# A change to a kernel

A Trainium2 kernel in raw Bass. Each change is traced through the code before it is run; then its result is given, and at the end why.

## The inputs

The reference program's inputs, by name, type and shape:

~~~text
L0_attn_a_x: float32 [2, 2048, 256]
L0_attn_a_Wq: float32 [256, 1024]
L0_attn_a_Wk: float32 [256, 1024]
L0_attn_a_Wv: float32 [256, 1024]
L0_attn_a_Wo: float32 [1024, 256]
L0_attn_a_bo: float32 [256]
L0_attn_b_W_q: float32 [256, 256]
L0_attn_b_W_k: float32 [256, 256]
L0_attn_b_W_v: float32 [256, 256]
L0_attn_b_W_o: float32 [256, 256]
L0_attn_b_log_c: float32 []
L0_attn_b_beta: float32 []
L0_attn_b_attention_bias: float32 []
L0_ffn_W_lin: float32 [256, 256]
L0_ffn_b_lin: float32 [256]
L0_ffn_gate_w: float32 [8, 256]
L0_ffn_left: float32 [8, 256, 4]
L0_ffn_right: float32 [8, 4, 256]
~~~

## The kernel

This version passes the check below. Parts that the changes do not touch are left out, as marked.

~~~python
from contextlib import ExitStack
import concourse.bass as bass
from concourse import mybir
F32 = mybir.dt.float32
F32R = mybir.dt.float32r
BF16 = mybir.dt.bfloat16
U32 = mybir.dt.uint32
ALU = mybir.AluOpType
ACT = mybir.ActivationFunctionType
AX = mybir.AxisListType
P = 128
BATCH, SEQ, D = 2, 2048, 256
TB = SEQ // P
NT = BATCH * TB
KC = D // P
LN_EPS = 1e-5
BANK = 512
class Env:
    pass
def make_env(nc, ctx):
    e = Env()
    e.ctx = ctx
    e.X = ctx.enter_context(nc.sbuf_tensor("X", [P, NT, D], F32))
# ... lines 24 to 30 left out
def stage_load(nc, env, x):
    with ExitStack() as ctx:
# ... lines 33 to 37 left out
        def _(sp):
            for q in range(4):
                sl = slice(q * NT // 4, (q + 1) * NT // 4)
                sp.dma_start(env.X[:, sl, :], xv[:, sl, :]).then_inc(x_loaded, 16)
            sp.wait_ge(x_loaded, 64)
# ... lines 43 to 52 left out
def stage_ln_stats(nc, env, name):
    with ExitStack() as ctx:
# ... lines 55 to 57 left out
        step = env.ctx.enter_context(nc.semaphore(f"{name}_step"))
        var_done = env.ctx.enter_context(nc.semaphore(f"{name}_var_done"))
        std_done = env.ctx.enter_context(nc.semaphore(f"{name}_std_done"))
        block = ctx.enter_context(nc.Block())
        @block.vector
        def _(dve):
            with dve.Fori(0, NT) as t:
                nc.vector.bn_stats(stats[:, bass.ds(t, 1), :].rearrange("p a s -> p (a s)"),
                                   env.X[:, bass.ds(t, 1), :].rearrange("p a d -> p (a d)")).then_inc(stats_done, 1)
            dve.wait_ge(stats_done, NT)
            m0, v0, m1, v1 = (stats[:, :, i] for i in (1, 2, 4, 5))
            nc.vector.tensor_tensor(tmp[:, 0, :], m0, m1, ALU.add).then_inc(step, 1)
            nc.vector.tensor_tensor(tmp[:, 1, :], m0, m1, ALU.subtract).then_inc(step, 1)
            nc.vector.tensor_tensor(tmp[:, 2, :], v0, v1, ALU.add).then_inc(step, 1)
            dve.wait_ge(step, 3)
            nc.vector.tensor_scalar(env.mean[:, :], tmp[:, 0, :], 0.5, None, ALU.mult).then_inc(step, 1)
            nc.vector.tensor_tensor(tmp[:, 3, :], tmp[:, 1, :], tmp[:, 1, :], ALU.mult).then_inc(step, 1)
            dve.wait_ge(step, 5)
            nc.vector.tensor_scalar(tmp[:, 3, :], tmp[:, 3, :], D / 4.0, None, ALU.mult).then_inc(step, 1)
            dve.wait_ge(step, 6)
            nc.vector.tensor_tensor(tmp[:, 0, :], tmp[:, 2, :], tmp[:, 3, :], ALU.add).then_inc(var_done, 1)
            dve.wait_ge(std_done, 1)
            nc.vector.reciprocal(env.rstd[:, :], tmp[:, 1, :]).then_inc(step, 1)
            dve.wait_ge(step, 7)
        @block.scalar
        def _(act):
            act.wait_ge(var_done, 1)
            nc.scalar.activation(tmp[:, 1, :], tmp[:, 0, :], ACT.Sqrt, bias=env.ln_eps[:, 0:1],
                                 scale=1.0 / D).then_inc(std_done, 1)
E, R = 8, 4
NB_OUT = D + E + E * R
def stage_ffn(nc, env, name, w_cat, right_aug, out=None):
    RA = E * R + 1
    with ExitStack() as ctx:
        def sb(n, shape, dt=F32):
            return ctx.enter_context(nc.sbuf_tensor(f"{name}_{n}", shape, dt))
        def sem(n):
            return env.ctx.enter_context(nc.semaphore(f"{name}_{n}"))
        wc = sb("wc", [P, KC, NB_OUT])
        ra = sb("ra", [RA, D])
        iota = sb("iota", [P, E])
        xn = sb("xn", [P, 2, D])
        xnT = sb("xnT", [P, 2, D])
# ... lines 101 to 115 left out
        passed = sem("passed")
        block = ctx.enter_context(nc.Block())
        def ps_xT(j):
            return env.psum[:, j * BANK:j * BANK + D]
        def ps_joint(j, a, b):
            return env.psum[:, (2 + j) * BANK + a:(2 + j) * BANK + b]
        def ps_tlT(j):
            return env.psum[0:RA, (4 + j) * BANK:(4 + j) * BANK + P]
        def tile_of_X(t):
            return env.X[:, bass.ds(t, 1), :].rearrange("p a d -> p (a d)")
        @block.sync
        def _(sp):
            sp.dma_start(wc[:, :, :], w_cat.rearrange("(c p) n -> p c n", p=P)).then_inc(w_loaded, 16)
            sp.dma_start(ra[:, :], right_aug).then_inc(w_loaded, 16)
            if out is not None:
                ov = out.rearrange("(t p) d -> p t d", p=P)
                for q in range(8):
                    n = NT // 8
                    sp.wait_ge(x_added, (q + 1) * n)
                    sp.dma_start(ov[:, q * n:(q + 1) * n, :], env.X[:, q * n:(q + 1) * n, :]).then_inc(stored, 16)
                sp.wait_ge(stored, 16 * 8)
# ... lines 137 to 143 left out
        def _(dve):
            n_chain = [0]
            def link(ins, per_iter, i, k):
                ins.then_inc(chain, 1)
                dve.wait_ge(chain, i * per_iter + k)
                dve.sem_inc(passed, 1)
            def normalize(t, j, first=False):
                if not first:
# ... lines 152 to 157 left out
            def route(t, j):
                dve.wait_ge(joint_done, t + 1)
                nc.vector.reduce_max(nmax[:, j:j + 1], ps_joint(j, D, D + E), AX.X, negate=True).then_inc(max_done, 1)
# ... lines 161 to 171 left out
                nc.vector.tensor_tensor(tl[:, j, 0:E * R].rearrange("p (e r) -> p e r", r=R),
                                        ps_joint(j, D + E, NB_OUT).rearrange("p (e r) -> p e r", r=R),
                                        wgt[:, j, 2, :].unsqueeze(2).to_broadcast([P, E, R]),
                                        ALU.mult).then_inc(tl_done, 1)
            def add(t, j):
                dve.wait_ge(lora_done, t + 1)
                nc.vector.tensor_tensor(tile_of_X(t), ps_joint(j, 0, D), tile_of_X(t), ALU.add).then_inc(x_added, 1)
            for j in range(2):
                nc.vector.tensor_scalar(xn[:, j, :], env.X[:, j, :], env.mean[:, j:j + 1], env.rstd[:, j:j + 1],
                                        ALU.subtract, ALU.mult).then_inc(xn_done, 1)
            with dve.Fori(0, NT // 2 - 1) as pair:
# ... lines 183 to 188 left out
            for j in range(2):
                route(NT - 2 + j, j)
            for j in range(2):
                dve.wait_ge(lora_done, NT - 1 + j)
                nc.vector.tensor_tensor(env.X[:, NT - 2 + j, :], ps_joint(j, 0, D), env.X[:, NT - 2 + j, :],
                                        ALU.add).then_inc(x_added, 1)
            dve.wait_ge(x_added, NT)
        @block.scalar
        def _(act):
# ... lines 198 to 200 left out
            def exps(t, j):
                act.wait_ge(max_done, t + 1)
                nc.scalar.activation(prob[:, j, :], ps_joint(j, D, D + E), ACT.Exp, bias=nmax[:, j:j + 1],
                                     accum_out=zsum[:, j:j + 1]).then_inc(exp_done, 1)
# ... lines 205 to 210 stand in the diff
                    transposed(t + j, j)
                for j in range(2):
                    exps(t + j, j)
                for j in range(2):
                    weighted(t + j, j)
        @block.tensor
        def _(pe):
# ... lines 218 to 231 left out
            def lora(t, j):
                pe.wait_ge(tl_done, t + 1)
                pe.sem_inc(passed, 1)
                nc.tensor.transpose(ps_tlT(j), tl[:, j, :], env.ident[:, :]).then_inc(tlT_done, 1)
                pe.wait_ge(tlT_copied, t + 1)
                nc.tensor.matmul(ps_joint(j, 0, D), tlT[:, j, :], ra[:, :], start=False, stop=True,
# ... lines 238 to 244 left out
            with pe.Fori(1, NT // 2) as pair:
# ... lines 246 to 255 left out
NIB = SEQ // IB
SCALE = DH ** -0.5
NEG = -1e30
def stage_attn_a(nc, env, wqk, wv, wo, bo, slopes):
    UNITS = 2 * TB
    chunks, evacs = [], []
    for u in range(UNITS):
        n = (u // 2 + 1) * P
        chunks.append([(a, min(a + 2 * BANK, n)) for a in range(0, n, 2 * BANK)])
# ... lines 265 to 273 left out
    def count(flags, upto):
        return sum(flags[:upto])
    n_dve = count(on_dve, NEV)
# ... lines 277 to 280 left out
    with ExitStack() as ctx:
        def sb(n, shape, dt=F32):
            return ctx.enter_context(nc.sbuf_tensor(f"a_{n}", shape, dt))
        def sem(n):
            return env.ctx.enter_context(nc.semaphore(f"a_{n}"))
        xn = sb("xn", [P, 4, D])
        xnT = sb("xnT", [P, KC, SEQ])
        wqk_sb = sb("wqk", [P, 2, 2, KC, 2, DH])
        wv_sb = sb("wv", [P, KC, 2 * DH])
        wo_sb = sb("wo", [P, D])
        bo_sb = sb("bo", [P, D])
        slope_sb = sb("slope", [P, HA])
        iota_j = sb("iota_j", [P, SEQ])
        bias = sb("bias", [P, 2, SEQ])
        mask = sb("mask", [P, P], BF16)
        q_st = sb("q_st", [P, 2, SEQ], F32R)
        k_hi = sb("k_hi", [P, 2, SEQ], F32R)
        k_lo = sb("k_lo", [P, 2, SEQ], F32R)
        v_sb = sb("v", [P, TB, 2 * DH])
        srow = sb("srow", [P, ROWS, SEQ])
# ... lines 301 to 313 left out
        scores_done, max_done, nmax_done = sem("scores_done"), sem("max_done"), sem("nmax_done")
        exp_done, zinv_done, zrep_done = sem("exp_done"), sem("zinv_done"), sem("zrep_done")
        probT_done, act_evac, dve_evac = sem("probT_done"), sem("act_evac"), sem("dve_evac")
        zT_done, zT_copied, av_done, oT_done = sem("zT_done"), sem("zT_copied"), sem("av_done"), sem("oT_done")
        op_done, x_added = sem("op_done"), sem("x_added")
        passed = sem("passed")
        block = ctx.enter_context(nc.Block())
        def bank(i, a=0, b=BANK):
            return env.psum[:, i * BANK + a:i * BANK + b]
        def ps_scores(c, width):
            return env.psum[:, (c % 2) * 2 * BANK:(c % 2) * 2 * BANK + width]
        def evacuate(eng, copy, u, g, dve_side):
            h, it = u % 2, u // 2
            il = it % 2
            for i, (a, z) in enumerate(evacs[u]):
# ... lines 329 to 331 left out
                eng.wait_ge(probT_done, g * NEV + e + 1)
                if it % 2 == 0 and i == 0 or (it % 2 == 0 and count(on_dve, e) == count(on_dve, evac0[u]) and dve_side):
                    if it >= 2:
                        eng.wait_ge(av_done, g * NIB + it // 2)
                    else:
                        eng.wait_ge(av_done, g * NIB)
# ... lines 338 to 340 left out
        def _(sp):
            sp.dma_start(bo_sb[:, :], bo.to_broadcast([P, D])).then_inc(consts, 16)
            sp.dma_start(slope_sb[:, :], slopes.to_broadcast([P, HA])).then_inc(consts, 16)
            with sp.Fori(0, BATCH) as b:
                with sp.Fori(0, PAIRS) as hp:
                    g = b * PAIRS + hp
                    sp.wait_ge(proj_done, g * NPROJ)
                    for h in range(2):
                        for c in range(2):
                            sp.dma_start(wqk_sb[:, h, :, :, c, :],
                                         wqk[bass.ds(hp * 2 + h, 1)].rearrange("a p t c d -> p (a t) c d")
                                         ).then_inc(w_loaded, 16)
                    sp.dma_start(wv_sb[:, :, :], wv[bass.ds(hp, 1)].rearrange("a p c d -> p (a c) d")).then_inc(w_loaded, 16)
                    sp.wait_ge(op_done, g * NIB)
                    sp.dma_start(wo_sb[:, :], wo[bass.ds(hp, 1)].rearrange("a p d -> p (a d)")).then_inc(wo_loaded, 16)
        @block.gpsimd
        def _(pool):
            pool.iota(iota_j[:, :], pattern=[[1, SEQ]], base=0, channel_multiplier=0,
# ... lines 359 to 364 left out
        def _(dve):
            dve.wait_ge(consts, 32)
            dve.wait_ge(iota_done, 1)
            with dve.Fori(0, BATCH) as b:
                with dve.Fori(0, TB // 4) as quad:
                    for j in range(4):
                        t = b * TB + quad * 4 + j
                        dve.wait_ge(xT_done, (b * TB + quad * 4) * 1)
                        xt = env.X[:, bass.ds(t, 1), :].rearrange("p a d -> p (a d)")
                        nc.vector.tensor_scalar(xn[:, j, :], xt, env.mean[:, bass.ds(t, 1)],
                                                env.rstd[:, bass.ds(t, 1)], ALU.subtract, ALU.mult).then_inc(xn_done, 1)
                    for j in range(4):
                        t = b * TB + quad * 4 + j
                        xt = env.X[:, bass.ds(t, 1), :].rearrange("p a d -> p (a d)")
                        dve.wait_ge(xn_done, t + 1)
                        nc.vector.tensor_tensor(xt, xt, bo_sb[:, :], ALU.add).then_inc(x_added, 1)
                with dve.Fori(0, PAIRS) as hp:
                    g = b * PAIRS + hp
                    added = b * TB + TB + g * NIB
                    for h in range(2):
                        dve.wait_ge(max_done, g * NCH)
                        nc.vector.tensor_scalar(bias[:, h, :], iota_j[:, :], slope_sb[:, bass.ds(hp * 2 + h, 1)],
                                                -1.0 / SCALE, ALU.mult, ALU.mult).then_inc(bias_done, 1)
                    for v in range(NQK):
                        blk, h, t = v // 4, v // 2 % 2, v % 2
                        cols = slice(blk * BANK, (blk + 1) * BANK)
# ... lines 391 to 399 left out
                    for s in range(STEPS):
                        u = s
                        if u < UNITS:
# ... lines 403 to 407 left out
                            for i, (a, z) in enumerate(chunks[u]):
                                dve.wait_ge(scores_done, g * NCH + chunk0[u] + i + 1)
                                dve.sem_inc(passed, 1)
                                nc.vector.tensor_tensor_reduce(
                                    out=srow[:, row, a:z], in0=ps_scores(chunk0[u] + i, z - a), in1=bias[:, h, a:z],
                                    scale=1.0, scalar=-3e38, op0=ALU.add, op1=ALU.max,
# ... lines 414 to 431 left out
                        for ib in range(NIB):
                            if av_step[ib] + 1 == s:
                                dve.wait_ge(av_done, g * NIB + ib + 1)
# ... lines 435 to 441 left out
                            if op_step[ib] + 1 == s:
                                dve.wait_ge(op_done, g * NIB + ib + 1)
                                dve.wait_ge(x_added, added + ib)
                                xt = env.X[:, bass.ds(b * TB + 2 * ib, 2), :].rearrange("p a d -> p (a d)")
                                nc.vector.tensor_tensor(xt, bank(6 + ib % 2), xt, ALU.add).then_inc(x_added, 1)
                        if 0 <= s - LAG < UNITS:
                            evacuate(dve, nc.vector.tensor_copy, s - LAG, g, True)
# ... lines 449 to 454 stand in the diff
                        k = (b * (TB // 4) + quad) * KC + c
                        act.wait_ge(xT_done, (b * TB + quad * 4 + 4))
                        nc.scalar.activation(xnT[:, c, bass.ds(quad * BANK, BANK)], bank(4 + c), ACT.Copy
                                             ).then_inc(xT_copied, 1)
                with act.Fori(0, PAIRS) as hp:
                    g = b * PAIRS + hp
                    act.wait_ge(av_done, g * NIB)
# ... lines 462 to 465 left out
                    act.wait_ge(scores_done, g * NCH)
                    for v in range(NQK):
                        blk, h, t = v // 4, v // 2 % 2, v % 2
                        cols = slice(blk * BANK, (blk + 1) * BANK)
# ... lines 470 to 472 left out
                    for s in range(STEPS):
                        if 0 <= s - 1 < UNITS:
# ... lines 475 to 477 left out
                            nc.scalar.activation(srow[:, u % ROWS, 0:n], srow[:, u % ROWS, 0:n], ACT.Exp,
                                                 bias=nmax[:, u:u + 1], scale=SCALE,
                                                 accum_out=zsum[:, u:u + 1]).then_inc(exp_done, 1)
                        for ib in range(NIB):
                            if av_step[ib] == s:
                                act.wait_ge(av_done, g * NIB + ib + 1)
                                act.wait_ge(oT_done, g * NIB + ib)
                                nc.scalar.activation(zT[:, :], bank(6 + ib % 2, IB, BANK), ACT.Copy).then_inc(zT_copied, 1)
# ... lines 486 to 488 left out
        def _(pe):
            pe.wait_ge(mask_done, 2)
            with pe.Fori(0, BATCH) as b:
                with pe.Fori(0, TB // 4) as quad:
# ... lines 493 to 500 left out
                pe.sem_inc(passed, 1)
                with pe.Fori(0, PAIRS) as hp:
# ... lines 503 to 512 left out
                    for v in range(NQK):
# ... lines 514 to 518 left out
                        for c in range(KC):
                            last = nc.tensor.matmul(bank((NV + v) % 4),
                                                    wqk_sb[:, h, t, c, :, :].rearrange("p a d -> p (a d)"),
                                                    xnT[:, c, blk * BANK:(blk + 1) * BANK],
# ... lines 523 to 525 left out
                    def scores(u):
                        it, h = u // 2, u % 2
                        rows = slice(it * P, (it + 1) * P)
                        for i, (a, z) in enumerate(chunks[u]):
# ... lines 530 to 532 left out
                            for s0 in range(a, z, BANK):
                                s1 = min(s0 + BANK, z)
                                o = ps_scores(c, 2 * BANK)[:, s0 - a:s1 - a]
# ... lines 536 to 542 left out
                            last.then_inc(scores_done, 1)
                    def transposes(u):
                        pe.wait_ge(exp_done, g * UNITS + u + 1)
                        for i, (a, z) in enumerate(evacs[u]):
                            e = evac0[u] + i
                            p = e - 2
                            if p >= 0:
                                if on_dve[p]:
                                    pe.wait_ge(dve_evac, g * n_dve + count(on_dve, p + 1))
                                else:
                                    pe.wait_ge(act_evac, g * n_act + p + 1 - count(on_dve, p + 1))
# ... lines 554 to 560 left out
                    def product_with_v(ib):
# ... lines 562 to 572 left out
                        pe.wait_ge(dve_evac, g * n_dve + count(on_dve, e))
                        pe.wait_ge(act_evac, g * n_act + e - count(on_dve, e))
# ... lines 575 to 580 left out
                        last.then_inc(av_done, 1)
# ... lines 582 to 600 left out
HB, DB = 16, 16
GUARD = 1e-5
FLOOR = 1e-12
AUG = DB + 2
SPLITS = 7
Q_PARTS, K_PARTS = "hmlhmhl", "hmlmhlh"
KST = SPLITS * AUG
# ... lines 608 to 626 stand in the diff
        w_in = y_ring[:, 3, 0:KC * 3 * D].rearrange("p (c n) -> p c n", c=KC)
        sq = a_ring[:, 0, 0:2 * 3 * D].rearrange("p (j n) -> p j n", j=2)
        osq = y_ring[:, 0:2, :].rearrange("p a n -> p (a n)")
        oT = y_ring[:, 2, 0:2 * D].rearrange("p (j n) -> p j n", j=2)
        wo_sb = y_ring[:, 3, 0:KC * D].rearrange("p (c n) -> p c n", c=KC)
        ra_rep = sb("ra_rep", [P, 2, SEQ])
        qT = sb("qT", [KST, 2, SEQ], BF16)
        kT = sb("kT", [KST, 2, SEQ], BF16)
        v_aug = sb("v_aug", [P, 2, TB, 32])
# ... lines 636 to 638 left out
        arr = sb("arr", [P, 4, TB * HB])
        o_sb = sb("o_sb", [P, BANK])
        zinv = sb("zinv", [P, TB])
        sc = sb("sc", [P, 24])
        NS_Q, E_K, EN_K, CAP_K = range(4)
        tmp = a_ring[:, 0, :].rearrange("p (i n) -> p i n", n=TB * HB)
        nsq = a_ring[:, 1, 0:3 * TB * HB].rearrange("p (i n) -> p i n", n=TB * HB)
        ons = a_ring[:, 2, 0:3 * TB * HB].rearrange("p (i n) -> p i n", n=TB * HB)
        raT = a_ring[:, 3, 0:2 * P].rearrange("p (c k) -> p c k", c=2)
# ... lines 648 to 654 stand in the diff
        block = ctx.enter_context(nc.Block())
        def bank(i, a=0, b=BANK):
            return env.psum[:, i * BANK + a:i * BANK + b]
        def half_ps(j):
            return env.psum[:, j * 2 * BANK:(j + 1) * 2 * BANK]
        (LOGC, BETA, C, SC, NEG_S, SHIFT, XMAX, ONE, MINUS1, C2, NEG_C) = range(11)
        def col(i, n=1):
# ... lines 662 to 677 stand in the diff
                sp.wait_ge(S["ra_stored"], (b + 1) * 16)
                def load_ra(h, j):
                    g = b * HB + h
                    if not (isinstance(h, int) and h < 2):
                        sp.wait_ge(S["scores_read"], (g - 1) * 2 * NCHK)
                    else:
                        sp.wait_ge(S["scores_read"], b * HB * 2 * NCHK)
                    src = ra_scratch[bass.ds(b, 1)].rearrange("a (t h) k -> (a h) t k", h=HB)[bass.ds(h, 1)]
                    sp.dma_start(ra_rep[:, j, :].rearrange("p (t k) -> p t k", k=P), src.to_broadcast([P, TB, P])
                                 ).then_inc(S[f"ra_loaded{j}"], 16)
                load_ra(0, 0)
                load_ra(1, 1)
                with sp.Fori(0, HB // 2 - 1) as i:
                    load_ra(i * 2 + 2, 0)
# ... lines 692 to 697 stand in the diff
            nc.gpsimd.memset(v_aug[:, :, :, :], 0.0).then_inc(S["zeroed"], 1)
# ... lines 699 to 711 stand in the diff
                def of(i):
                    return arr[:, i, :].rearrange("p (t h) -> p t h", h=HB)[:, :, bass.ds(h, 1)]
                def toks(i):
# ... lines 715 to 724 stand in the diff
                step(nc.gpsimd.memset(aug[:, 0, :, DB + 1:AUG], 1.0))
                step(nc.gpsimd.tensor_copy(aug[:, 1, :, 0:DB], toks(1)))
                step(nc.gpsimd.tensor_copy(aug[:, 1, :, DB:DB + 1], of(E_K)))
                step(nc.gpsimd.tensor_copy(aug[:, 1, :, DB + 1:AUG], of(EN_K)))
                sync()
                pool.wait_ge(S["grpT_done"], g * 4)
                pool.sem_inc(S["passed"], 1)
                a2 = aug[:, :, :, :].rearrange("p a t d -> p (a t) d")
                s2 = stack[:, :, :, :, :].rearrange("p a t s d -> p (a t) s d")
                for i in range(3):
                    step(nc.gpsimd.tensor_copy(s2[:, :, i, :], a2))
                    sync()
                    if i < 2:
                        step(nc.gpsimd.tensor_tensor(a2, a2, s2[:, :, i, :], ALU.subtract))
                        sync()
                for i, order in enumerate((Q_PARTS, K_PARTS)):
                    for n_s in range(3, SPLITS):
                        step(nc.gpsimd.tensor_copy(stack[:, i, :, n_s, :], stack[:, i, :, "hml".index(order[n_s]), :]))
# ... lines 743 to 756 stand in the diff
            def link(ins):
                n_chain[0] += 1
                ins.then_inc(S["chain"], 1)
                dve.wait_ge(S["chain"], n_chain[0])
            T = 11
            dve.sem_inc(S["sum_done"], A_RING)
            dve.wait_ge(S["scal_loaded"], 16)
            link(nc.vector.memset(col(ONE), 1.0))
            link(nc.vector.memset(col(MINUS1), -1.0))
# ... lines 766 to 785 left out
            link(nc.vector.tensor_scalar(col(NEG_S), col(T + 3), -1.0, None, ALU.mult))
            link(nc.vector.tensor_scalar(col(SHIFT), col(T + 3), MAX_DIST / 2, None, ALU.mult))
# ... lines 788 to 801 left out
            def t3(x):
                return x.rearrange("p t (h d) -> p t h d", d=DB)
            with dve.Fori(0, BATCH) as b:
                base[0], base[1] = b * FACTORS + n0, 0
                dve.wait_ge(S["x_added"], b * TB)
                for t in range(TB):
                    if t >= 4:
                        dve.wait_ge(S["xT_done"], b * TB + t - 3)
                    nc.vector.tensor_scalar(xn[:, t % 4, :], env.X[:, bass.ds(b * TB + t, 1), :].rearrange("p a d -> p (a d)"),
                                            env.mean[:, bass.ds(b * TB + t, 1)], env.rstd[:, bass.ds(b * TB + t, 1)],
                                            ALU.subtract, ALU.mult).then_inc(S["xn_done"], 1)
                nh = nsq.rearrange("p a (t h) -> p a t h", h=HB)
                for t in range(TB):
                    dve.wait_ge(S["sq_done"], b * TB + t + 1)
                    nc.vector.reduce_sum(nh[:, :, t, :], sq[:, t % 2, :].rearrange("p (a h d) -> p a h d", a=3, d=DB),
                                         AX.X).then_inc(S["nsq_done"], 1)
# ... lines 818 to 838 left out
                for i, f in enumerate((3, 4, 2)):
                    dst = tok[:, i, :, :].rearrange("p t n -> p (t n)").rearrange("p (n d) -> p n d", d=DB)
                    chained(nc.vector.tensor_tensor(dst, dst, tmp[:, f, :].unsqueeze(2).to_broadcast([P, TB * HB, DB]),
                                                    ALU.mult))
                dve.sem_inc(S["factors_done"], 1)
                def root_sum(g, k):
# ... lines 845 to 851 stand in the diff
                    dve.wait_ge(S["sum_done"], g * NCHK + k + 1)
                    for s in range(2):
                        dve.wait_ge(S["scores_done"], g * 2 * NCHK + 2 * k + s + 1)
                        nc.vector.scalar_tensor_tensor(out=a[:, s * HALF:(s + 1) * HALF],
                                                       in0=ra_rep[:, j, s * HALF:(s + 1) * HALF], scalar=cap[:, j, k:k + 1],
                                                       in1=half_ps(s), op0=ALU.min, op1=ALU.mult).then_inc(S["scores_read"], 1)
                def clamp(g, k):
                    a = a_ring[:, slot(A_RING, k), :]
                    dve.wait_ge(S["scores_read"], g * 2 * NCHK + 2 * k + 2)
                    nc.vector.tensor_scalar(a, a, 1.0, 1.0 + GUARD, ALU.add, ALU.max).then_inc(S["a_ready"], 1)
# ... lines 862 to 865 left out
                def out_copy(g):
                    dve.wait_ge(S["av_done"], av((g + 1) * NCHK))
                    dve.wait_ge(S["oT_done"], g)
                    nc.vector.tensor_copy(o_sb[:, :], out_bank(g_par)).then_inc(S["o_copied"], 1)
                def out_scale(g, h):
# ... lines 871 to 873 left out
                    nc.vector.reciprocal(z.unsqueeze(3), o[:, :, :, DB:DB + 1]).then_inc(S["arr_freed"], 1)
                    dve.wait_ge(S["arr_freed"], g + 1)
                    for i in range(4):
                        dst = t3(tok[:, 0, 4 * i:4 * i + 4, :])[:, :, bass.ds(h, 1), :].rearrange("p t a d -> p t (a d)")
                        last = nc.vector.tensor_tensor(dst, o[:, i, :, 0:DB],
                                                       z[:, i, :].unsqueeze(2).to_broadcast([P, 4, DB]), ALU.mult)
# ... lines 880 to 882 left out
                for i in range(4):
                    group_copied(b * HB, i, 0)
                dve.wait_ge(S["grp_copied"], b * HB * 4 + 4)
                def head(h, j, first, last):
# ... lines 887 to 898 stand in the diff
                        if not first and k == 11:
                            out_scale(g - 1, h - 1)
# ... lines 901 to 906 stand in the diff
                    head(i * 2 + 2, 0, False, False)
                head(HB - 1, 1, False, True)
                g = b * HB + HB
                for k in range(NCHK - D_LAG, NCHK):
                    root_sum(g, k - NCHK)
                g_par = 1
                out_copy(g - 1)
                out_scale(g - 1, HB - 1)
                dve.wait_ge(S["o_done"], g * 4)
                o_all = tok[:, 0, :, :].rearrange("p t n -> p (t n)")
                dve.wait_ge(S["av_done"], av(g * NCHK))
                nc.vector.tensor_tensor(osq, o_all, o_all, ALU.mult).then_inc(S["osq_done"], 1)
                dve.wait_ge(S["osq_done"], b + 1)
                nc.vector.reduce_sum(ons[:, 0, :], osq.rearrange("p (n d) -> p n d", d=DB), AX.X).then_inc(S["osum_done"], 1)
                dve.wait_ge(S["oroot_done"], b + 1)
                chained(nc.vector.tensor_scalar(ons[:, 1, :], ons[:, 1, :], col(SC), 1e-30, ALU.mult, ALU.max))
                chained(nc.vector.reciprocal(ons[:, 0, :], ons[:, 1, :]))
                chained(nc.vector.tensor_scalar(ons[:, 1, :], ons[:, 0, :], col(XMAX), 1.0, ALU.mult, ALU.min))
                o3 = o_all.rearrange("p (n d) -> p n d", d=DB)
                nc.vector.tensor_tensor(o3, o3, ons[:, 1, :].unsqueeze(2).to_broadcast([P, TB * HB, DB]), ALU.mult
# ... lines 927 to 932 stand in the diff
                    chained(nc.vector.tensor_copy(col(T + 10), col(ONE)))
                assert base[1] == FACTORS, base[1]
                dve.wait_ge(S["x_added"], (b + 1) * TB)
        @block.scalar
        def _(act):
            act.wait_ge(S["gz_done"], 1)
            T = 11
            nc.scalar.activation(col(T + 2, 2), col(T, 2), ACT.Exp).then_inc(S["scal"], 1)
            act.wait_ge(S["scal"], 1)
            nc.scalar.activation(col(T + 4, 2), col(T + 2, 2), ACT.Ln, bias=col(ONE)).then_inc(S["scal"], 1)
            act.wait_ge(S["gz_done"], 2)
            nc.scalar.activation(col(SC), col(C), ACT.Sqrt).then_inc(S["scal"], 1)
            act.wait_ge(S["gz_done"], 3)
            nc.scalar.activation(col(T + 9), col(T + 7), ACT.Ln).then_inc(S["scal"], 1)
            with act.Fori(0, BATCH) as b:
                act.wait_ge(S["x_added"], b * TB)
                for q in range(TB // 4):
                    act.wait_ge(S["xT_done"], b * TB + 4 * q + 4)
                    for c in range(KC):
                        nc.scalar.activation(xnT[:, c, q * BANK:(q + 1) * BANK], bank(4 + c), ACT.Copy
                                             ).then_inc(S["xT_copied"], 1)
                for t in range(TB):
                    act.wait_ge(S["proj_done"], b * TB + t + 1)
                    ps = half_ps(t % 2)[:, 0:3 * D]
                    if t >= 2:
                        act.wait_ge(S["nsq_done"], b * TB + t - 1)
                    nc.scalar.activation(sq[:, t % 2, :], ps, ACT.Square).then_inc(S["sq_done"], 1)
                    nc.scalar.activation(tok[:, :, t, :], ps.rearrange("p (a n) -> p a n", a=3), ACT.Copy
                                         ).then_inc(S["tok_copied"], 1)
                act.wait_ge(S["nsq_done"], (b + 1) * TB)
                nc.scalar.activation(tmp[:, 0:3, :], nsq, ACT.Sqrt).then_inc(S["root_all"], 1)
                act.wait_ge(S["x_all"], b + 1)
                nc.scalar.activation(tmp[:, 3:5, :], tmp[:, 0:2, :], ACT.Tanh).then_inc(S["th_all"], 1)
# ... lines 966 to 998 stand in the diff
                for t in range(TB):
                    act.wait_ge(S["loT_done"], b * TB + t + 1)
                    if t >= 2:
                        act.wait_ge(S["out_done"], b * TB + t - 1)
                    nc.scalar.activation(oT[:, t % 2, :], bank(t % 2, 0, D), ACT.Copy).then_inc(S["loT_copied"], 1)
        @block.tensor
        def _(pe):
            pe.sem_inc(S["av_done"], Y_RING)
            with pe.Fori(0, BATCH) as b:
# ... lines 1008 to 1017 left out
                for t in range(TB):
                    if t >= 2:
                        pe.wait_ge(S["tok_copied"], b * TB + t - 1)
                    for a, z in ((0, BANK), (BANK, 3 * D)):
# ... lines 1022 to 1040 left out
                def scores(g, k, j, first):
                    for s in range(2):
                        n = g * 2 * NCHK + 2 * k + s
                        if first and k == 0:
                            pe.wait_ge(S["scores_read"], g * 2 * NCHK)
                        elif k > 0:
                            pe.wait_ge(S["scores_read"], n - 1)
                        else:
                            pe.wait_ge(S["scores_read"], g * 2 * NCHK - (1 - s))
                        for i in range(2):
                            cs = slice(s * HALF + i * BANK, s * HALF + (i + 1) * BANK)
                            last = nc.tensor.matmul(half_ps(s)[:, i * BANK:(i + 1) * BANK], kT[:, j, k * P:(k + 1) * P],
                                                    qT[:, j, cs], start=True, stop=True)
                        last.then_inc(S["scores_done"], 1)
# ... lines 1055 to 1064 stand in the diff
                    return g_first[0] if g_first[0] is not None else g - 1
                g_first = [None]
                def out_transposes(g):
                    pe.wait_ge(S["o_copied"], g + 1)
                    for c in range(4):
                        last = nc.tensor.transpose(bank(6, c * P, (c + 1) * P), o_sb[:, c * P:(c + 1) * P], env.ident[:, :])
                    last.then_inc(S["oT_done"], 1)
                for i in range(4):
                    group(b * HB, i, 0)
                pe.wait_ge(S["grp_copied"], b * HB * 4 + 4)
                def head(h, j, first, last):
                    g = b * HB + h
                    for k in range(NCHK):
                        scores(g, k, j, first)
                        if k >= AV_LAG:
                            g_first[0] = b * HB if first else None
                            product(g, k - AV_LAG, j)
                            g_first[0] = None
                        elif not first:
                            product(g - 1, k + NCHK - AV_LAG, 1 - j)
                        if not first and k == 10:
                            out_transposes(g - 1)
                        if not last and 12 <= k < 16:
                            if k == 12:
                                pe.wait_ge(S["o_done"], g * 4)
                                pe.wait_ge(S["scores_read"], g * 2 * NCHK)
                            group(g + 1, k - 12, 1 - j)
                    if not last:
                        pe.wait_ge(S["grp_copied"], (g + 2) * 4)
                        pe.sem_inc(S["passed"], 1)
                head(0, 0, True, False)
                with pe.Fori(0, HB // 2 - 1) as i:
                    head(i * 2 + 1, 1, False, False)
                    head(i * 2 + 2, 0, False, False)
                head(HB - 1, 1, False, True)
                g = b * HB + HB
                for k in range(NCHK - AV_LAG, NCHK):
# ... lines 1102 to 1105 left out
                for t in range(TB):
# ... lines 1107 to 1115 left out
                    for c in range(KC):
                        last = nc.tensor.matmul(bank(2 + t % 2, 0, D), oT[:, t % 2, c * P:(c + 1) * P], wo_sb[:, c, :],
                                                start=(c == 0), stop=(c == KC - 1))
                    last.then_inc(S["out_done"], 1)
# ... lines 1120 to 1125 stand in the diff
        stage_ln_stats(nc, env, "ln0")
        stage_attn_a(nc, env, wqk, wv, wo, bo, slopes)
# ... lines 1128 to 1134 stand in the diff
    import numpy as np
    import concourse.bacc as _bacc
    from concourse.bass_utils import run_bass_kernel_spmd as _run
    i = {k[3:]: np.asarray(v) for k, v in inputs.items()}
    wqk = np.stack([i[n].reshape(KC, P, HA, DH).transpose(2, 1, 0, 3) for n in ("attn_a_Wq", "attn_a_Wk")], 2)
    base = np.float32((2.0 ** 8) ** (1.0 / HA))
    slopes = (np.float32(1.0) / base ** np.arange(1, HA + 1, dtype=np.float32)).reshape(1, HA)
    arrays = {
        "x": i["attn_a_x"].reshape(BATCH * SEQ, D),
        "wqk": wqk,
        "wv": i["attn_a_Wv"].reshape(KC, P, PAIRS, 2 * DH).transpose(2, 1, 0, 3),
        "wo": i["attn_a_Wo"].reshape(PAIRS, 2 * DH, D),
        "bo": i["attn_a_bo"].reshape(1, D),
        "slopes": slopes,
        "w_cat": np.concatenate([i["ffn_W_lin"].T, i["ffn_gate_w"].T, i["ffn_left"].transpose(1, 0, 2).reshape(D, E * R)], 1),
        "right_aug": np.concatenate([i["ffn_right"].reshape(E * R, D), i["ffn_b_lin"].reshape(1, D)], 0),
        "w_qkv": np.concatenate([i["attn_b_W_q"].T, i["attn_b_W_k"].T, i["attn_b_W_v"].T], 1),
        "w_o": i["attn_b_W_o"].T,
# ... lines 1153 to 1156 left out
    for name, a in arrays.items():
        a = np.ascontiguousarray(a)
        fed[f"in_{name}_dram"] = a
        args[name] = nc.dram_tensor(f"in_{name}_dram", a.shape, F32, kind="ExternalInput").ap()
    args["out"] = nc.dram_tensor("out_0_dram", (BATCH * SEQ, D), F32, kind="ExternalOutput").ap()
    program(nc, **args)
    r = _run(nc, [fed], core_ids=[0])
    return r.results[0]["out_0_dram"].reshape(BATCH, SEQ, D)
~~~

## The check

Each version is built for the chip and then run in the instruction-level simulator with its race detector on. The run must end, and the outputs must be finite and agree with the reference within bounds. A version can fail by a data race, a semaphore race, a deadlock, NaN or inf, wrong values, a read of memory that it has not written, or a refusal by the build. The simulator fills memory that was never written with NaN and refuses most reads of bytes that still belong to an earlier tile.

## Change 1, to the kernel above

~~~diff
--- before.py
+++ after.py
@@ -205,6 +205,7 @@
             def weighted(t, j):
                 act.wait_ge(tlT_done, t + 1)
                 nc.scalar.activation(tlT[:, j, :], ps_tlT(j), ACT.Copy).then_inc(tlT_copied, 1)
+            nc.scalar.preload_act_table_set("exp_and_others")
             with act.Fori(0, NT // 2) as pair:
                 t = pair * 2
                 for j in range(2):
@@ -449,6 +450,7 @@
                 dve.wait_ge(x_added, (b + 1) * (TB + NIB * PAIRS))
         @block.scalar
         def _(act):
+            nc.scalar.preload_act_table_set("exp_and_others")
             with act.Fori(0, BATCH) as b:
                 with act.Fori(0, TB // 4) as quad:
                     for c in range(KC):
@@ -608,19 +610,21 @@
 COLS = SEQ
 NCHK = TB
 HALF = COLS // 2
-A_RING, Y_RING = 4, 4
+A_RING, Y_RING = 4, 8
 BATCHED = 4
-AV_LAG = 6
+SQUARES = "PDAAPDDAPDAAPDDA"
+AV_LAG = Y_RING + 1
 D_LAG = 4
 MAX_DIST = 14.4
-def stage_attn_b(nc, env, w_qkv, w_o, scalars, ra_scratch):
+def stage_attn_b(nc, env, w_qkv, w_o, scalars, ra_scratch, x_scratch):
     with ExitStack() as ctx:
         def sb(n, shape, dt=F32):
             return ctx.enter_context(nc.sbuf_tensor(f"b_{n}", shape, dt))
         def sem(n):
             return env.ctx.enter_context(nc.semaphore(f"b_{n}"))
         tok = sb("tok", [P, 3, TB, D])
-        y_ring = sb("y_ring", [P, Y_RING, COLS])
+        y_ring = sb("y_ring", [P, Y_RING // 2, COLS])
+        x_ring = env.X[:, :, :].rearrange("p t d -> p (t d)").rearrange("p (s n) -> p s n", n=COLS)
         a_ring = sb("a_ring", [P, A_RING, COLS])
         xnT = y_ring[:, 0:KC, :]
         xn = y_ring[:, 2, :].rearrange("p (j d) -> p j d", d=D)[:, 0:4, :]
@@ -648,7 +652,7 @@
         names = ("scal_loaded scal chain w_loaded wo_loaded zeroed xn_done xT_done xT_copied proj_done tok_copied "
                  "sq_done nsq_done root_all x_all th_all ra_done raT_done raT_copied ra_stored ra_loaded0 ra_loaded1 factors_done "
                  "pool_step stack_done grpT_done grp_copied "
-                 "scores_done scores_read a_ready sq_chunk root_done sum_done ln_done w_done av_done "
+                 "x_saved x_back v_ready scores_done scores_read a_ready sq_A sq_D sq_P root_done sum_done ln_done w_done av_done "
                  "o_copied oT_done o_done osq_done osum_done oroot_done o_scaled loT_done loT_copied out_done "
                  "x_added gz_done arr_freed passed").split()
         S = {n: sem(n) for n in names}
@@ -662,16 +666,32 @@
             return sc[:, i:i + n]
         def slot(ring, k):
             return k % ring
+        def y_slot(k):
+            s = k % Y_RING
+            return y_ring[:, s, :] if s < Y_RING // 2 else x_ring[:, s - Y_RING // 2, :]
         def av(n):
             return n + Y_RING
         def summed(n):
             return n + A_RING
+        def squared(g, k):
+            return g * SQUARES.count(SQUARES[k]) + SQUARES[:k].count(SQUARES[k])
+        def square_by(eng, engine, name, g, k):
+            if SQUARES[k] != name:
+                return
+            eng.wait_ge(S["a_ready"], g * NCHK + k + 1)
+            eng.wait_ge(S["av_done"], g * NCHK + k + 1)
+            a = a_ring[:, slot(A_RING, k), :]
+            engine.tensor_tensor(y_slot(k), a, a, ALU.mult).then_inc(S["sq_" + name], 1)
         @block.sync
         def _(sp):
             sp.dma_start(sc[:, LOGC:BETA + 1], scalars.to_broadcast([P, 2])).then_inc(S["scal_loaded"], 16)
             with sp.Fori(0, BATCH) as b:
                 sp.wait_ge(S["x_added"], b * TB)
                 sp.dma_start(w_in, w_qkv.rearrange("(c p) n -> p c n", p=P)).then_inc(S["w_loaded"], 16)
+                xs = x_scratch.rearrange("(t p) d -> p t d", p=P)
+                for q in range(4):
+                    ts = slice(q * NT // 4, (q + 1) * NT // 4)
+                    sp.dma_start(xs[:, ts, :], env.X[:, ts, :]).then_inc(S["x_saved"], 16)
                 sp.wait_ge(S["raT_copied"], b + 1)
                 sp.dma_start(ra_scratch[bass.ds(b, 1)].rearrange("a (c p) k -> p (a c) k", p=P), raT
                              ).then_inc(S["ra_stored"], 16)
@@ -692,6 +712,11 @@
                     load_ra(i * 2 + 3, 1)
                 sp.wait_ge(S["av_done"], av((b + 1) * HB * NCHK))
                 sp.dma_start(wo_sb, w_o.rearrange("(c p) n -> p c n", p=P)).then_inc(S["wo_loaded"], 16)
+                sp.wait_ge(S["x_saved"], (b + 1) * 64)
+                for q in range(4):
+                    ts = slice(q * NT // 4, (q + 1) * NT // 4)
+                    sp.dma_start(env.X[:, ts, :], xs[:, ts, :]).then_inc(S["x_back"], 16)
+                sp.wait_ge(S["x_back"], (b + 1) * 64)
         @block.gpsimd
         def _(pool):
             count = [0]
@@ -699,13 +724,17 @@
             pool.wait_ge(S["zeroed"], 1)
             nc.gpsimd.memset(v_aug[:, :, :, DB:DB + 1], 1.0).then_inc(S["zeroed"], 1)
             pool.wait_ge(S["zeroed"], 2)
-            PREP = 21
-            def prep(b, h, j):
+            PREP = 20
+            def prep(b, h, j, squares=False):
                 g = b * HB + h
+                todo = [k for k in range(NCHK) if SQUARES[k] == "P"] if squares else []
+                every = PREP // max(len(todo), 1)
                 n = [0]
                 def step(ins):
                     n[0] += 1
                     ins.then_inc(S["pool_step"], 1)
+                    if todo and n[0] % every == 0:
+                        square_by(pool, nc.gpsimd, "P", g - 1, todo.pop(0))
                 def sync():
                     pool.wait_ge(S["pool_step"], g * PREP + n[0])
                     pool.sem_inc(S["passed"], 1)
@@ -715,10 +744,8 @@
                     return tok[:, i, :, :].rearrange("p t (h d) -> p t h d", d=DB)[:, :, bass.ds(h, 1), :].rearrange(
                         "p t a d -> p t (a d)")
                 if not (isinstance(h, int) and h < 2):
-                    pool.wait_ge(S["av_done"], av((g - 1) * NCHK))
                     pool.wait_ge(S["scores_read"], (g - 1) * 2 * NCHK)
                     pool.sem_inc(S["passed"], 1)
-                step(nc.gpsimd.tensor_copy(v_aug[:, j, :, 0:DB], toks(2)))
                 step(nc.gpsimd.tensor_copy(cap[:, j, :].unsqueeze(2), of(CAP_K)))
                 step(nc.gpsimd.tensor_copy(aug[:, 0, :, 0:DB], toks(0)))
                 step(nc.gpsimd.tensor_copy(aug[:, 0, :, DB:DB + 1], of(NS_Q)))
@@ -743,14 +770,23 @@
                 sync()
                 assert n[0] == PREP, n[0]
                 pool.sem_inc(S["stack_done"], 1)
+                if not (isinstance(h, int) and h < 2):
+                    pool.wait_ge(S["av_done"], av((g - 1) * NCHK))
+                    pool.sem_inc(S["passed"], 1)
+                nc.gpsimd.tensor_copy(v_aug[:, j, :, 0:DB], toks(2)).then_inc(S["v_ready"], 1)
+                while todo:
+                    square_by(pool, nc.gpsimd, "P", g - 1, todo.pop(0))
             with pool.Fori(0, BATCH) as b:
                 pool.wait_ge(S["factors_done"], b + 1)
                 pool.sem_inc(S["passed"], 1)
                 prep(b, 0, 0)
-                prep(b, 1, 1)
+                pool.wait_ge(S["x_saved"], (b + 1) * 64)
+                prep(b, 1, 1, squares=True)
                 with pool.Fori(0, HB // 2 - 1) as i:
-                    prep(b, i * 2 + 2, 0)
-                    prep(b, i * 2 + 3, 1)
+                    prep(b, i * 2 + 2, 0, squares=True)
+                    prep(b, i * 2 + 3, 1, squares=True)
+                for k in range(NCHK):
+                    square_by(pool, nc.gpsimd, "P", b * HB + HB - 1, k)
         @block.vector
         def _(dve):
             n_chain = [0]
@@ -845,7 +881,7 @@
                     n = g * NCHK + k
                     dve.wait_ge(S["root_done"], n + 1)
                     kk = k % NCHK
-                    y = y_ring[:, slot(Y_RING, kk), :]
+                    y = y_slot(kk)
                     nc.vector.tensor_tensor(y, a_ring[:, slot(A_RING, kk), :], y, ALU.add).then_inc(S["sum_done"], 1)
                 def argument(g, k, j):
                     a = a_ring[:, slot(A_RING, k), :]
@@ -887,12 +923,13 @@
                     nonlocal g_par
                     g = b * HB + h
                     dve.wait_ge(S[f"ra_loaded{j}"], (g - j) * 8 + 16)
-                    dve.wait_ge(S["pool_step"], g * 21 + 21)
+                    dve.wait_ge(S["pool_step"], g * 20 + 20)
                     for k in range(NCHK):
                         if k >= D_LAG or not first:
                             root_sum(g, k - D_LAG)
                         argument(g, k, j)
                         clamp(g, k)
+                        square_by(dve, nc.vector, "D", g, k)
                         if not first and k == 9:
                             g_par = 1 - j
                             out_copy(g - 1)
@@ -901,6 +938,7 @@
                         if not last and 12 <= k < 16:
                             group_copied(g + 1, k - 12, 1 - j)
                 g_par = 0
+                dve.wait_ge(S["x_saved"], (b + 1) * 64)
                 head(0, 0, True, False)
                 with dve.Fori(0, HB // 2 - 1) as i:
                     head(i * 2 + 1, 1, False, False)
@@ -927,6 +965,7 @@
                                         ).then_inc(S["o_scaled"], 1)
                 for t in range(TB):
                     dve.wait_ge(S["out_done"], b * TB + t + 1)
+                    dve.wait_ge(S["x_back"], (b + 1) * 64)
                     xt = env.X[:, bass.ds(b * TB + t, 1), :].rearrange("p a d -> p (a d)")
                     nc.vector.tensor_tensor(xt, bank(2 + t % 2, 0, D), xt, ALU.add).then_inc(S["x_added"], 1)
                 while base[1] < FACTORS:
@@ -966,33 +1005,45 @@
                 act.wait_ge(S["raT_done"], b + 1)
                 nc.scalar.activation(raT, bank(6, 0, 2 * P).rearrange("p (c k) -> p c k", c=2), ACT.Copy
                                      ).then_inc(S["raT_copied"], 1)
-                def head(g):
-                    for n in range(NCHK // BATCHED):
-                        ks = list(range(n * BATCHED, (n + 1) * BATCHED))
-                        def y(k):
-                            return y_ring[:, slot(Y_RING, k), :]
-                        def square(k):
-                            act.wait_ge(S["a_ready"], g * NCHK + k + 1)
-                            act.wait_ge(S["av_done"], g * NCHK + k + 1)
-                            nc.scalar.activation(y(k), a_ring[:, slot(A_RING, k), :], ACT.Square).then_inc(S["sq_chunk"], 1)
-                        def root(k):
-                            act.wait_ge(S["sq_chunk"], g * NCHK + k + 1)
-                            nc.scalar.activation(y(k), y(k), ACT.Sqrt, bias=col(MINUS1)).then_inc(S["root_done"], 1)
-                        def log(k):
-                            act.wait_ge(S["sum_done"], summed(g * NCHK + k + 1))
-                            nc.scalar.activation(y(k), y(k), ACT.Ln).then_inc(S["ln_done"], 1)
-                        def weight(k):
-                            act.wait_ge(S["ln_done"], g * NCHK + k + 1)
-                            nc.scalar.activation(y(k), y(k), ACT.Exp, bias=col(SHIFT), scale=col(NEG_S)
-                                                 ).then_inc(S["w_done"], 1)
-                        for first, second in ((square, root), (log, weight)):
-                            for i, k in enumerate(ks):
-                                first(k)
-                                if i:
-                                    second(ks[i - 1])
-                            second(ks[-1])
-                with act.Fori(0, HB) as h:
-                    head(b * HB + h)
+                def square(g, k):
+                    if SQUARES[k] != "A":
+                        return
+                    act.wait_ge(S["a_ready"], g * NCHK + k + 1)
+                    act.wait_ge(S["av_done"], g * NCHK + k + 1)
+                    nc.scalar.activation(y_slot(k), a_ring[:, slot(A_RING, k), :], ACT.Square).then_inc(S["sq_A"], 1)
+                def root(g, k):
+                    act.wait_ge(S["sq_" + SQUARES[k]], squared(g, k) + 1)
+                    nc.scalar.activation(y_slot(k), y_slot(k), ACT.Sqrt, bias=col(MINUS1)).then_inc(S["root_done"], 1)
+                def log(g, k):
+                    act.wait_ge(S["sum_done"], summed(g * NCHK + k + 1))
+                    nc.scalar.activation(y_slot(k), y_slot(k), ACT.Ln).then_inc(S["ln_done"], 1)
+                def weight(g, k):
+                    act.wait_ge(S["ln_done"], g * NCHK + k + 1)
+                    nc.scalar.activation(y_slot(k), y_slot(k), ACT.Exp, bias=col(SHIFT), scale=col(NEG_S)
+                                         ).then_inc(S["w_done"], 1)
+                def batch(first, second, g, n):
+                    ks = range(n * BATCHED, (n + 1) * BATCHED)
+                    for k in ks:
+                        first(g, k)
+                        if k > ks[0]:
+                            second(g, k - 1)
+                    second(g, ks[-1])
+                def roots(g, n):
+                    batch(square, root, g, n)
+                def weights(g, n):
+                    nc.scalar.preload_act_table_set("natural_log_exp_and_others")
+                    batch(log, weight, g, n)
+                NB = NCHK // BATCHED
+                act.wait_ge(S["x_saved"], (b + 1) * 64)
+                roots(b * HB, 0)
+                with act.Fori(0, HB - 1) as h:
+                    for n in range(NB):
+                        roots(b * HB + h + (n + 1) // NB, (n + 1) % NB)
+                        weights(b * HB + h, n)
+                for n in range(NB):
+                    if n + 1 < NB:
+                        roots(b * HB + HB - 1, n + 1)
+                    weights(b * HB + HB - 1, n)
                 g = b * HB + HB
                 act.wait_ge(S["osum_done"], b + 1)
                 nc.scalar.activation(ons[:, 1, :], ons[:, 0, :], ACT.Sqrt).then_inc(S["oroot_done"], 1)
@@ -1055,10 +1106,11 @@
                 def product(g, k, j):
                     pe.wait_ge(S["w_done"], g * NCHK + k + 1)
                     if k == 0:
+                        pe.wait_ge(S["v_ready"], g + 1)
                         pe.wait_ge(S["o_copied"], g_before(g))
                     for i in range(4):
                         last = nc.tensor.matmul(bank(4 + j)[32 * i:32 * i + 32, :], v_aug[:, j, k, :],
-                                                y_ring[:, slot(Y_RING, k), i * BANK:(i + 1) * BANK],
+                                                y_slot(k)[:, i * BANK:(i + 1) * BANK],
                                                 start=(k == 0), stop=(k == NCHK - 1), skip_group_check=True)
                     last.then_inc(S["av_done"], 1)
                 def g_before(g):
@@ -1120,6 +1172,7 @@
                 pe.wait_ge(S["x_added"], (b + 1) * TB)
 def program(nc, x, wqk, wv, wo, bo, slopes, w_cat, right_aug, w_qkv, w_o, scalars, out):
     ra_scratch = nc.dram_tensor("ra_scratch", (BATCH, TB * HB, P), F32).ap()
+    x_scratch = nc.dram_tensor("x_scratch", (BATCH * SEQ, D), F32).ap()
     with ExitStack() as ctx:
         env = make_env(nc, ctx)
         stage_load(nc, env, x)
@@ -1128,7 +1181,7 @@
         stage_ln_stats(nc, env, "ln1")
         stage_ffn(nc, env, "ffn0", w_cat, right_aug)
         stage_ln_stats(nc, env, "ln2")
-        stage_attn_b(nc, env, w_qkv, w_o, scalars, ra_scratch)
+        stage_attn_b(nc, env, w_qkv, w_o, scalars, ra_scratch, x_scratch)
         stage_ln_stats(nc, env, "ln3")
         stage_ffn(nc, env, "ffn1", w_cat, right_aug, out=out)
 def kernel(**inputs):
~~~

### Trace

1. Hunks in order.
- The ffn and attn_a scalar blocks each gain a preload of `exp_and_others`.
- Constants: `Y_RING` 4 to 8, `AV_LAG` 6 to 9, new `SQUARES`. `y_ring` keeps 4 slots and `x_ring` views `env.X` as 4 more.
- Semaphores: `sq_chunk` becomes `sq_A`, `sq_D`, `sq_P`; `x_saved`, `x_back` and `v_ready` are new.
- Helpers `y_slot`, `squared`, `square_by` are added.
- SP saves X to `x_scratch` and restores it.
- Pool: `PREP` 21 to 20, squares interleaved into `prep`, the v copy moved after `stack_done`.
- DVE: `y_slot`, the literal 20, D squares, waits on `x_saved` and `x_back`.
- ACT: roots of the next batch go before weights of this one.
- PE: `product` waits `v_ready` and reads `y_slot`.
- `program` gains DRAM `x_scratch`.

2. Does `x_ring` fit? `env.X` holds 32*256 = 8192 floats per partition, which is 4 slots of 2048. `y_slot(4)` gives x_ring slot 0 and `y_slot(7)` slot 3, so it is in bounds. `y_ring` has 8//2 = 4 slots, so SBUF does not grow.

3. Could X be overwritten before it is saved? The four saves raise `x_saved` to 64 for b=0. ACT waits `(b + 1) * 64` before `roots(b * HB, 0)`, DVE before `head(0, ...)`, and Pool before the first `prep` with squares. Each wait takes the full total, so no partial count from four DMAs in flight is used. Those three lines close it.

4. Is the restore ordered? SP waits `av((b + 1) * HB * NCHK)`, so every product has read its slot, and then `x_saved`. DVE waits `x_back` at (b+1)*64 before adding. The next batch's save into `x_scratch` comes after SP's own `wait_ge(S["x_back"], ...)` and after `x_added`, so the DRAM buffer has neither a write-after-read nor a read-after-write gap.

5. Step count of `prep`. Cap copy 1, aug query copies 2 and 3, memset 4, aug key copies 5, 6, 7. The split loop has 3 copies and 2 subtracts, reaching 12. The order loops have 2*4 = 8, reaching 20. `PREP = 20` and DVE's `g * 20 + 20` agree.

6. Square counts. P is at 0, 4, 8, 12; D at 1, 5, 6, 9, 13, 14; A at 2, 3, 7, 10, 11, 15. `root` for k=6 waits `sq_D` >= g*6+2+1, the third D square. Each engine increments its own semaphore in k order, so the counts identify the right square. The Pool square takes fp32 SBUF operands only, with no PSUM, so it is legal.

7. What does slot reuse ask for? PE starts `av_done` at 8. `square_by` for chunk k waits `g * NCHK + k + 1`, so k+1-8 products of head g must be complete, the last being product k-8. PE issues `product(g, k - AV_LAG)` with lag 9 after `scores(k)`, so product k-8 is issued only after `scores(k+1)`.

8. Does that stop DVE? For D at k=9, product 1 is needed, issued after `scores(10)`. `scores(10)` waits `scores_read` 19 and 20 (head 0), which `argument(9)` supplied before the square. `w_done` for chunk 1 comes from `weights(.,0)` after `roots(.,1)`, which need `a_ready` up to chunk 7 and sums up to 3; DVE's `root_sum(3)` is at k=7. P squares 0 and 4 need no product of head 0. The DVE path moves.

9. Does it stop Pool? In `prep(b, 1, 1, squares=True)`, `every` = 20//4 = 5. The squares of head 0 fire after steps 5, 10, 15 and 20, for k = 0, 4, 8 and 12.
- k=0: `a_ready` 1, `av_done` 1 against the initial 8, passes.
- k=4: `av_done` 5, passes.
- k=8: `av_done` 9, so product 0 is needed. PE issues it after `scores(9)`; its `v_ready` >= 1 came from `prep(b, 0, 0)`. Passes.
- k=12: `av_done` 13, so product 4 is needed. PE issues it after `scores(13)`.

10. What does Pool hold back while it waits for k=12? The call sits inside `step` number 20, the last copy. After it come `sync()`, the assert, and only then `pool.sem_inc(S["stack_done"], 1)`. So `stack_done` for head 1 comes after product 4 of head 0.

11. Where does PE need the stack of head 1? In `head(0, 0, True, False)` at k=12 the order is `scores(12)`, `product(g, 3)`, then `group(g + 1, 0, 1)`. Completed products are 0 to 3, so `av_done` is 8+4 = 12. Pool asks for 13. Product 4 is in trip k=13, behind `group` on the same PE stream.

12. Does `group` wait for the stack? Its body is left out. Printed facts: Pool's `stack_done` is incremented once per head after all 20 steps, no printed line of another engine waits on it, and `group` is what turns `stack` into `grpT_done` for DVE's `group_copied`. Its lines are unchanged and cannot carry the new step count. The transposes of `stack` need an order after Pool's copies, which `stack_done` is for.

13. The cycle: PE stands in `group(1, 0)` waiting for `stack_done`; Pool stands before the k=12 square waiting for `av_done` 13; that needs `product(0, 4)` behind the group. Can another engine free it? `av_done` is incremented only by PE. ACT cannot raise it. DVE soon stops at `group_copied`. Nothing in the loop depends on timing. In the version before, Pool issued no squares inside `prep`, and its `av_done` wait in `prep` concerned head g-2 only, so the cycle is new.

14. Remaining places. The moved v copy waits `av((g - 1) * NCHK)`, the products of head g-2, which shared `v_aug[:, j]`; PE waits `v_ready` g+1 before product 0. `out_copy(g - 1)` at k=9 needs product (g-1, 15), issued by PE at k=8 of head g, ahead of anything that needs the copy; that holds. ACT's preload of `natural_log_exp_and_others` precedes Ln and Exp, and the Trainium skill's page "ScalarE: Activation LUTs" says that set has both. The preloads write no tensor.

15. Weighing. Save, restore, counts and ring reuse are ordered. The one fault is the three-way order of the Pool square for k=12, `stack_done`, and PE's `group` before product 4. It is met in the first head of batch 0 on every schedule, resting on the hidden `group` wait being on `stack_done`, as the printed increment implies. The forecast is a deadlock.

Verdict before the run: it deadlocks (chance of passing: 7 in 100).

### Result

The version deadlocked.

~~~text
DeadlockException: Deadlock detected!
simulate(): machine quiescent with 10 timeline(s) still parked — deadlock:
  Core 0: PE waits for PL, PL waits for PE.
  The program has branches, so an instruction said to be still to come may never run.
  Core 0: PE is stuck at I-7004 (RegisterAlu, just before kernel.py:1090): b_stack_done (Sem184) is 1 and must be >= 2. PL I-3780 (EventSemaphore, just before kernel.py:776) adds 1 on each pass of its loop, and PL is stuck in that loop at I-3858; 3 more instructions would add to it.
  Core 0: PL is stuck at I-3858 (TensorTensor, kernel.py:684): b_av_done (Sem200) is 12 and must be >= 13. PE I-6948 (Matmult, kernel.py:1112) adds 1 on each pass of its loop, and PE is stuck in that loop at I-7004; 63 more instructions would add to it.
  Core 0: DVE is stuck at I-4834 (TensorCopy, kernel.py:901): b_grpT_done (Sem185) is 4 and must be >= 5. PE I-6803 (Matmult, kernel.py:1090) adds 1 on each pass of its loop, and PE is stuck in that loop at I-7004; 15 more instructions would add to it.
  Core 0: ACT is stuck at I-6277 (Activation, kernel.py:1016): b_sq_P (Sem195) is 
~~~

## Trying a fix

Steps 9 to 13 found it: Pool parks in `square_by` for k=12, `b_av_done` 12 against 13, while PE's wait for `b_stack_done` 2 keeps product 4 back. That square must follow `stack_done`; a longer spacing leaves it to the `while todo` loop already there.

~~~diff
--- before.py
+++ after.py
@@ -729,5 +729,5 @@
                 g = b * HB + h
                 todo = [k for k in range(NCHK) if SQUARES[k] == "P"] if squares else []
-                every = PREP // max(len(todo), 1)
+                every = PREP // max(len(todo), 1) + 1
                 n = [0]
                 def step(ins):
~~~

With `every` at 6 the squares for k = 0, 4 and 8 fall at steps 6, 12 and 18, and k=12 follows `stack_done` and the v copy. The k=8 square needs only product 0, which PE issues before the first `group` of the next head. The 20 steps and the four `sq_P` increments per head stay. The remaining risk is a race or a wait in a left-out line that the deadlock hid; the printed waits across heads and batches appear to close. Chance of passing: 82 in 100.

The patched version passed the check.

The run confirms that all heads and both batches now end with correct values and no race reported; the patched version was not run on a chip. The patch cures the fault. It moves the k = 12 square, which already stood after the last of the 20 steps, behind `stack_done` and the v copy, and squares 0, 4 and 8 stand one, two and three steps later. "needs only product 0" holds among products; that square also waits `a_ready` for k = 8.

## Why change 1 failed

The rule comes from the code, in-order streams with crossed semaphore waits, and the message confirms it: work that waits on a consumer's later output may not stand ahead of the increment which that consumer needs first. Before the change the squares were ACT's, so a square that waited for a free slot did not stand in Pool's stream ahead of `stack_done`. The chip has the same waits and would hang (not run).

The trace in hindsight. Steps 9 to 11 decided it and hold.

Step 12 rested on the left-out body of `group`, inferred from the purpose of `stack_done`; the message settles it. Step 13's claim that DVE stops at `group_copied` is also borne out by the message's DVE line.

The failing run did not reach the restore of X in step 4 or the later-head orders of step 14. The patched version ran through both, and through the `x_saved` waits of step 3 in both batches, with those lines unchanged, and passed.

To carry over. When work with its own semaphore wait is interleaved into a producer's step sequence, compare each wait's value with what the consumer has issued before it needs an increment that stands behind that wait; here squares 0, 4 and 8 fit before `stack_done`, and 12 did not.
